# A change to a kernel

A Trainium2 kernel in raw Bass. Each change is traced through the code before it is run; then its result is given, and at the end why.

## The inputs

From the reference program:

~~~python
kernel_name = 'mk_flamingo_gated_d1_seqx_r8_9073a9'
~~~

The reference program's inputs, by name, type and shape:

~~~text
x: float32 [32, 64, 512]
ctx_4096: float32 [32, 64, 512]
g_xattn: float32 [1]
g_ffn: float32 [1]
L0_xattn_Wq: float32 [4096, 512]
L0_xattn_Wk: float32 [1024, 512]
L0_xattn_Wv: float32 [1024, 512]
L0_xattn_Wd: float32 [512, 4096]
L0_ffn_gate_w: float32 [1792, 512]
L0_ffn_gate_su: float32 [1792, 4]
L0_ffn_gate_sv: float32 [4, 512]
L0_ffn_up_w: float32 [1792, 512]
L0_ffn_up_su: float32 [1792, 4]
L0_ffn_up_sv: float32 [4, 512]
L0_ffn_down_w: float32 [512, 1792]
L0_ffn_down_su: float32 [512, 4]
L0_ffn_down_sv: float32 [4, 1792]
~~~

## The kernel

This version passes the check below. Parts that the changes do not touch are left out, as marked.

~~~python
from contextlib import ExitStack
import concourse.bass as bass
from concourse import mybir
F32 = mybir.dt.float32
F32R = mybir.dt.float32r
ALU = mybir.AluOpType
ACT = mybir.ActivationFunctionType
AX = mybir.AxisListType
P = 128
B, S, D = 32, 64, 512
T = B * S
TT = T // P
KC = D // P
HKV, G, DK = 8, 4, 128
C = 256
NCH = T // C
CB = C // S
CT = C // P
NU = HKV * NCH
# ... lines 20 to 29 stand in the diff
EPS = 1e-5
NB = 2
# ... lines 32 to 37 stand in the diff
def flamingo(nc, es, x, ctx_t, g_xattn, g_ffn, w1, wq, wd, wf, sf_l, sf_r, out):
    base = 16512
    def at(kib, name, shape, dt=F32):
        return nc.alloc_sbuf_tensor_at(name, shape, dt, offset=base + int(kib * 1024))
    def sem(name):
        return es.enter_context(nc.semaphore(name))
    def f32(ap):
        return ap.bitcast(F32)
    kd = nc.dram_tensor("k_scratch", [HKV, NCH, P, C], F32).ap()
    vd = nc.dram_tensor("v_scratch", [HKV, NCH, P, CT, DK], F32).ap()
    qd = nc.dram_tensor("q_scratch", [HKV, NCH, P, 2, CB, 2, S], F32).ap()
    ed = nc.dram_tensor("ffn_eff_scratch", [NP, P, D], F32).ap()
# ... lines 50 to 52 left out
    tg = at(1.25, "tg", [P, 2])
# ... lines 54 to 77 left out
    wq_raw = [at(135, "wq_raw0", [P, 2, D]), at(139, "wq_raw1", [P, 2, D])]
# ... lines 79 to 82 left out
    s1 = at(193, "s1", [P, BT])
    s5 = at(195, "s5", [P, BT])
    t1 = at(197, "t1", [P, BT])
    t2 = at(199, "t2", [P, BT])
    er_raw = [at(7, "er_raw0", [P, D]), at(205, "er_raw1", [P, D])]
    el_raw = [at(9, "el_raw0", [P, P]), at(207, "el_raw1", [P, P])]
    e_raw = at(161, "e_raw", [P, D])
    e_eff = at(19, "e_eff", [P, D])
    er = at(21, "er", [P, D], F32R)
    el = at(2, "el", [P, P], F32R)
    q_sb = [at(3, "q_sb0", [P, 2, CB, 2, S]), at(7, "q_sb1", [P, 2, CB, 2, S])]
    X = at(23, "X", [P, TT, D])
# ... lines 95 to 118 stand in the diff
    d_c0, d_c, d_g, d_x = sem("d_c0"), sem("d_c"), sem("d_g"), sem("d_x")
    d_ko = [sem(f"d_ko{n}") for n in range(4)]
    d_vo = [sem(f"d_vo{n}") for n in range(2)]
    d_wq = [sem(f"d_wq{n}") for n in range(2)]
    d_qo = [sem(f"d_qo{n}") for n in range(2)]
    d_e, d_eo, d_lr = sem("d_e"), sem("d_eo"), sem("d_lr")
    d_X, d_wd, d_out = sem("d_X"), sem("d_wd"), sem("d_out")
# ... lines 126 to 155 stand in the diff
    APPLY = {3 * n + 1: 4 + n for n in range(4)}
    COLUMNS = {3 * n + 2: 4 + n for n in range(4)}
    X_HI = {3 * n + 3: 4 + n for n in range(4)}
    X_LO = {3 * n + 4: 4 + n for n in range(4)}
    WD_FIRST = range(24, 28)
# ... lines 161 to 166 stand in the diff
    @block.sync
    def _(sp):
        def load_c(c):
            sp.wait_ge(a_chi, c)
# ... lines 171 to 184 left out
        def load_w1(part):
            i, j = W1_PARTS[part]
            sp.dma_start(w1_raw[:, i:j, :], w1[i:j].rearrange("n p d -> p n d")).then_inc(d_w1[part], 16)
# ... lines 188 to 225 left out
        def load_q_k(u):
            g, c = second(u)
            last = (c // 4) * NHP + 2 * g + 1
# ... lines 229 to 243 left out
        for part in range(1, 5):
            load_w1(part)
        load_c(1)
        for part in range(5, len(W1_PARTS)):
# ... lines 248 to 284 left out
        for q in range(NQ):
# ... lines 286 to 292 left out
            if q in range(NHP + 1, NHP + 5):
                n = q - NHP - 1
                sp.dma_start(X[:, 4 * n:4 * n + 4, :], x[4 * n:4 * n + 4].rearrange("n p d -> p n d")).then_inc(d_X, 16)
            if q == NHP + 5:
                sp.wait_ge(v_xlo, 8)
                for n in range(4):
                    sp.wait_ge(d_ko[n], 16 * NCH)
                for n in range(2):
                    sp.wait_ge(d_vo[n], 16 * NCH)
# ... lines 302 to 312 stand in the diff
            if i + 2 < NU:
                load_q_k(i + 2)
            if 2 <= i + 1 < NU:
                load_v(i + 1)
            if i == NU - 8:
                sp.wait_ge(g_wd, G * HKV)
# ... lines 319 to 339 stand in the diff
            n = 0
            for (ah, al), (bh, bl) in pairs:
                for a, b in ((ah, bh), (ah, bl), (al, bh)):
                    last = pe.matmul(to, a, b, start=(start and n == 0), stop=(stop and n == 3 * len(pairs) - 1),
                                     skip_group_check=onto)
                    n += 1
            return last
        def keys(c):
# ... lines 348 to 351 left out
            for h in range(HKV):
                to = bank[(h // 2) % 2][:, (h % 2) * C:(h % 2 + 1) * C]
# ... lines 354 to 359 left out
                if c == 0 and h == 0:
# ... lines 361 to 363 left out
                    last = three_pass(to, pairs[2:], start=False)
                else:
                    last = three_pass(to, pairs)
                if h % 2:
                    last.then_inc(p_k, 1)
        def values(c):
            p = c % 2
            for n in range(4):
                half, t = n // 2, n % 2
# ... lines 373 to 381 left out
        def columns(m):
            for p in range(2):
# ... lines 384 to 386 left out
                for k in range(KC):
                    last = pe.transpose(bank[4 + p][:, k * P:(k + 1) * P], x_st[:, p, k * P:(k + 1) * P], ident[:, :])
# ... lines 389 to 407 left out
        def product(q, n, to, a, b, onto=False):
            blk, p = q // NHP, q % 2
# ... lines 410 to 442 left out
        def scores(u):
# ... lines 444 to 447 left out
            for cb in range(CB):
                for ep in range(2):
                    n = 4 * (cb // 2) + 2 * ep + cb % 2
                    last = pe.matmul(bank[6][:, n * S:(n + 1) * S],
# ... lines 452 to 454 left out
        def prob_transposes(u):
# ... lines 456 to 460 left out
            for t in range(CT):
                for ep in range(2):
                    last = pe.transpose(bank[7][:, (2 * t + ep) * P:(2 * t + ep + 1) * P],
# ... lines 464 to 466 left out
        def weighted_values(u):
            pe.wait_ge(a_pt, u + 1)
            pe.wait_ge(d_v[u % 2], 16 * (u // 2 + 1))
            if u:
                pe.wait_ge(v_o, 2 * u)
            else:
                pe.wait_ge(a_xt, 16)
            for t in range(CT):
                for b in range(2):
                    rows = slice(b * S, (b + 1) * S)
                    last = pe.matmul(bank[4 + b][:, t * 256:(t + 1) * 256], v_sb[u % 2][rows, t, :],
                                     pt[rows, t, :], start=True, stop=True)
            last.then_inc(p_o, 1)
        def output(u, t):
            par, ob = (u // NCH) % 2, u % 2
            if t == 0:
                pe.wait_ge(a_o, 2 * u + 2)
                pe.wait_ge(v_o, 2 * u + 2)
                pe.wait_ge(g_wd, 4 * (u // NCH) + 4)
                pe.wait_ge(a_wd, 4 * (u // NCH) + 4)
            if u:
                pe.wait_ge(v_y, 2 * u + t - 1)
# ... lines 489 to 495 stand in the diff
            for p in range(2):
                pe.wait_ge(g_xn, 2 * m + p + 1)
                for k in range(KC):
                    last = pe.transpose(bank[banks[p]][:, k * P:(k + 1) * P], xn2[:, p, k * P:(k + 1) * P], ident[:, :])
                last.then_inc(p_xt2, 1)
        for q in range(NQ - 1):
# ... lines 502 to 571 stand in the diff
            a.wait_ge(d_c, 16 * (c + 1))
            if c >= 2:
                a.wait_ge(p_v, 4 * (c - 1))
            a.activation(c_hi[c % 2][:, :, :], c_raw[:, :, :], ACT.Copy).then_inc(a_chi, 1)
        def keys_out(c):
            for n in range(4):
# ... lines 578 to 582 left out
                a.activation(k_st[:, 2 * n:2 * n + 2, :], bank[n % 2][:, :].rearrange("p (h t) -> p h t", h=2),
                             ACT.Copy).then_inc(a_k, 1)
        def x_columns(m):
# ... lines 586 to 588 left out
            a.activation(xb[:, 1:3, :, :], bank[4][:, :].rearrange("p (n k t) -> p n k t", n=2, k=2),
                         ACT.Copy).then_inc(a_xt, 1)
            a.wait_ge(p_xt, 2 * m + 2)
            a.activation(xb[:, 0:4:3, :, :], bank[5][:, :].rearrange("p (n k t) -> p n k t", n=2, k=2),
                         ACT.Copy).then_inc(a_xt, 1)
        def x_hi(m):
            blk, s = m // 4, m % 4
# ... lines 596 to 646 left out
        def output_hi(g, e):
            if e == 0:
                a.wait_ge(d_wd, 16 * (g + 1))
                if g >= 2:
                    a.wait_ge(p_y, 2 * NCH * (g - 1))
# ... lines 652 to 654 left out
            a.activation(wd_hi[g % 2][:, e, :], wd_raw[:, e, :], ACT.Copy).then_inc(a_wd, 1)
# ... lines 656 to 658 left out
        def probs_out(u):
# ... lines 660 to 662 left out
            a.activation(pt[:, :, :].rearrange("p t k -> p (t k)"), bank[7][:, :], ACT.Copy).then_inc(a_pt, 1)
        def out_hi(u):
            a.wait_ge(p_o, u + 1)
            if u >= 2:
                a.wait_ge(p_y, 2 * u - 2)
            for b in range(2):
# ... lines 669 to 702 stand in the diff
            if n == 1:
                a.wait_ge(d_c, 16)
                a.activation(c_hi[0][:, 2:, :], c_raw[:, 2:, :], ACT.Copy).then_inc(a_chi, 1)
            a.wait_ge(d_w1[n // 2 + 1 if n else 0], 16)
            a.activation(wk_hi[:, n, :, :].rearrange("p k d -> p (k d)"), w1_raw[:, n, :], ACT.Copy).then_inc(a_w1, 1)
# ... lines 708 to 712 left out
        a.activation(tg[:, :], graw[:, :], ACT.Tanh).then_inc(a_tanh, 1)
# ... lines 714 to 723 left out
        for q in range(NQ):
            quad(q)
            if q in WD_FIRST:
                if q == WD_FIRST[0]:
# ... lines 728 to 762 stand in the diff
            part = slice(2 * half, 2 * half + 2)
            v.wait_ge(a_chi if half else a_c0, 1)
            v.tensor_tensor(c_lo[0][:, part, :], c_raw[:, part, :], f32(c_hi[0][:, part, :]),
                            ALU.subtract).then_inc(c_split if half else v_c0, 1)
        def values_out(c):
            for n in range(4):
                half, t = n // 2, n % 2
                v.wait_ge(p_v, 4 * c + n + 1)
                if c:
                    v.wait_ge(d_vo[half], 16 * c)
                v.tensor_copy(v_st[:, half, :, t, :],
                              bank[2 + t][:, :].rearrange("p (h d) -> p h d", h=4)).then_inc(v_v, 1)
                if n == 1 and c >= E_FROM:
                    lr_lo(2 * (c - E_FROM) + 1)
        def ln_stats(n, rows):
# ... lines 778 to 780 left out
            v.tensor_tensor(mean[:, :], bn[:, :, 1], bn[:, :, 4], ALU.add).then_inc(v_ln, 1)
            v.tensor_tensor(half_gap[:, :], bn[:, :, 1], bn[:, :, 4], ALU.subtract).then_inc(v_ln, 1)
            v.tensor_tensor(veps[:, :], bn[:, :, 2], bn[:, :, 5], ALU.add).then_inc(v_ln, 1)
# ... lines 784 to 800 left out
        def x_lo(m):
            blk, s = m // 4, m % 4
# ... lines 803 to 807 left out
            cols = slice(s * P, (s + 1) * P)
# ... lines 809 to 824 left out
        def quad(q):
# ... lines 826 to 850 left out
            to = q_st[q % 2]
# ... lines 852 to 872 left out
        def normalised(u):
            v.wait_ge(a_exp, u + 1)
            v.tensor_reduce(row_sum[:, :], prob[:, :, :], AX.X, ALU.add).then_inc(v_sum, 1)
# ... lines 876 to 878 left out
            v.tensor_tensor(prob[:, :, :], prob[:, :, :],
                            row_inv[:, :].rearrange("p (n o) -> p n o", o=1).broadcast_to(rows),
                            ALU.mult).then_inc(v_p, 1)
        def out_lo(u):
            if u >= 2:
                v.wait_ge(p_y, 2 * u - 2)
            if u == 1:
                v.wait_ge(d_eo, 16 * NP)
            for b in range(2):
                v.wait_ge(a_o, 2 * u + b + 1)
                lo, hi = (o[:, :, :].rearrange("p e (t b s) -> p b t e s", t=CT, b=2)[:, b]
                          for o in (o_lo[u % 2], o_hi[u % 2]))
                v.tensor_tensor(lo, bank[4 + b][:, :].rearrange("p (t e s) -> p t e s", t=CT, e=G), f32(hi),
                                ALU.subtract).then_inc(v_o, 1)
        def add_to_x(u, t):
            v.wait_ge(p_y, 2 * u + t + 1)
# ... lines 895 to 929 stand in the diff
        c0_lo(0)
        for n in range(HKV):
            if n == 1:
                c0_lo(1)
            v.wait_ge(a_w1, n + 1)
            v.tensor_tensor(wk_lo[:, n, :, :].rearrange("p k d -> p (k d)"), w1_raw[:, n, :],
                            f32(wk_hi[:, n, :, :]).rearrange("p k d -> p (k d)"), ALU.subtract).then_inc(v_wk, 1)
        for n in range(2 * KC):
            half, k = n // KC, n % KC
            v.wait_ge(d_w1[(HKV + n) // 2 + 1], 16)
            v.tensor_copy(wv_hi[:, half, k, :], w1_raw[:, HKV + n, :]).then_inc(v_wvh, 1)
            v.wait_ge(v_wvh, n + 1)
            v.tensor_tensor(wv_lo[:, half, k, :], w1_raw[:, HKV + n, :], f32(wv_hi[:, half, k, :]),
                            ALU.subtract).then_inc(v_wv, 1)
# ... lines 944 to 955 left out
        for q in range(NQ):
            quad(q)
            if q == NQ - 2:
# ... lines 959 to 966 stand in the diff
            if i < NU:
                masked_minus_max(i)
            if i <= NU:
# ... lines 970 to 989 stand in the diff
        g.memset(mask2[:, :, :], 0.0).then_inc(g_const, 1)
        g.memset(neg_half[:, :], -0.5).then_inc(g_const, 1)
        g.wait_ge(g_const, 3)
# ... lines 993 to 996 left out
        def c_lo_of(c):
# ... lines 998 to 1000 left out
            g.tensor_tensor(c_lo[c % 2][:, :, :], c_raw[:, :, :], f32(c_hi[c % 2][:, :, :]),
                            ALU.subtract).then_inc(c_split, 1)
        def ln_pow(n):
            g.wait_ge(v_eps, n + 1)
            g.tensor_tensor(rstd[:, :], veps[:, :], neg_half[:, :], ALU.pow).then_inc(g_pow, 1)
        def x_sums(m):
            g.wait_ge(a_xt, 2 * m + 2)
            g.tensor_tensor(xb[:, 4], xb[:, 0], xb[:, 1], ALU.subtract).then_inc(g_t, 1)
            g.tensor_tensor(xb[:, 6], xb[:, 3], xb[:, 0], ALU.subtract).then_inc(g_t, 1)
            g.wait_ge(g_t, 4 * m + 1)
            g.tensor_tensor(xb[:, 5], xb[:, 3], xb[:, 4], ALU.subtract).then_inc(g_t, 1)
            g.wait_ge(g_t, 4 * m + 3)
            g.tensor_tensor(xb[:, 7], xb[:, 5], xb[:, 2], ALU.subtract).then_inc(g_t, 1)
        def left_sums(q):
# ... lines 1015 to 1022 left out
            a11, a12 = wq_raw[p][:, 0, :D // 2], wq_raw[p][:, 0, D // 2:]
            a21, a22 = wq_raw[p][:, 1, :D // 2], wq_raw[p][:, 1, D // 2:]
            to = [ws[p][:, n, :, :].rearrange("p k d -> p (k d)") for n in range(4)]
            g.tensor_tensor(to[0], a21, a22, ALU.add).then_inc(g_s, 1)
            g.tensor_tensor(to[2], a11, a21, ALU.subtract).then_inc(g_s, 1)
            g.wait_ge(g_s, 4 * q + 1)
            g.tensor_tensor(to[1], to[0], a11, ALU.subtract).then_inc(g_s, 1)
            g.wait_ge(g_s, 4 * q + 3)
            g.tensor_tensor(to[3], a12, to[1], ALU.subtract).then_inc(g_s, 1)
        def left_lo(q):
            p = q % 2
            raws = (wq_raw[p][:, 0, :], wq_raw[p][:, 1, D // 2:], ws[p][:, :, :, :].rearrange("p n k d -> p (n k d)"))
            for n, (part, raw) in enumerate(zip((slice(0, 2), slice(2, 3), slice(3, 7)), raws)):
                g.wait_ge(a_wa, 3 * q + n + 1)
                g.tensor_tensor(wa_lo[p][:, part, :, :].rearrange("p n k d -> p (n k d)"), raw,
                                f32(wa_hi[p][:, part, :, :]).rearrange("p n k d -> p (n k d)"),
                                ALU.subtract).then_inc(g_wa, 1)
        def output_lo(h, e):
            g.wait_ge(a_wd, 4 * h + e + 1)
            g.tensor_tensor(wd_lo[h % 2][:, e, :], wd_raw[:, e, :], f32(wd_hi[h % 2][:, e, :]),
                            ALU.subtract).then_inc(g_wd, 1)
        def apply2(m):
            g.wait_ge(g_pow, 8 + m + 1)
            if m:
                g.wait_ge(p_xt2, 2 * m)
# ... lines 1048 to 1064 stand in the diff
            if c + 1 < NCH:
                c_lo_of(c + 1)
            if 3 <= c <= 6:
                x_sums(c - 3)
            if 2 <= c <= 5:
                ln_pow(c - 2)
# ... lines 1071 to 1073 left out
        for q in range(NQ):
# ... lines 1075 to 1077 left out
                left_sums(q + 2)
            if q in STATS:
                ln_pow(STATS[q])
            if q in COLUMNS:
# ... lines 1082 to 1100 stand in the diff
    from concourse.bass_utils import run_bass_kernel_spmd
    a = {k: np.asarray(v) for k, v in inputs.items()}
    K4 = lambda w: w.reshape(KC, P, -1)
    wk = K4(a["L0_xattn_Wk"].T).reshape(KC, P, HKV, DK).transpose(2, 1, 0, 3).reshape(HKV, P, D)
    wv = K4(a["L0_xattn_Wv"].T).reshape(KC, P, 2, 512).transpose(2, 0, 1, 3).reshape(2 * KC, P, 512)
    wq = K4(a["L0_xattn_Wq"].T).reshape(KC, P, HKV, G, DK).transpose(2, 1, 3, 0, 4).reshape(HKV, P, G * D)
    wd = a["L0_xattn_Wd"].T.reshape(HKV, G, DK, D).transpose(0, 2, 1, 3).reshape(HKV, P, G * D)
    ctx = a["ctx_4096"].reshape(NCH, C, KC, P).transpose(0, 3, 2, 1)
    up = [K4(a[f"L0_ffn_{n}_w"].T).reshape(KC, P, NJ, P).transpose(2, 1, 0, 3).reshape(NJ, P, D) for n in ("gate", "up")]
    down = a["L0_ffn_down_w"].T.reshape(NJ, P, D)
    wf = np.stack([*up, down], 1).reshape(NP, P, D)
    su, sv = ({n: a[f"L0_ffn_{n}_{x}"] for n in ("gate", "up", "down")} for x in ("su", "sv"))
    left, right = np.zeros((NJ, 3, 4, 32, P), np.float32), np.zeros((NJ, 3, 4, 32, KC, P), np.float32)
    for n, name in enumerate(("gate", "up", "down")):
        for s in range(KC):
            rows = slice(R * s, R * s + R)
# ... lines 1117 to 1133 left out
~~~

## The check

Each version is built for the chip and then run in the instruction-level simulator with its race detector on. The run must end, and the outputs must be finite and agree with the reference within bounds. A version can fail by a data race, a semaphore race, a deadlock, NaN or inf, wrong values, a read of memory that it has not written, or a refusal by the build. The simulator fills memory that was never written with NaN and refuses most reads of bytes that still belong to an earlier tile.

## Change 1, to the kernel above

~~~diff
--- before.py
+++ after.py
@@ -20,10 +20,6 @@
 I = 1792
 NJ = I // P
 NP = 3 * NJ
-FC = 512
-NFC = T // FC
-FT = FC // P
-NIG = NJ // 2
 R = 4
 SCALE = float(DK) ** -0.5
 MASKED = -3.0e38
@@ -32,6 +28,7 @@
 BT = T // (2 * NB)
 NHP = HKV * G // 2
 NQ = NB * NHP
+NF = NB * NJ
 def bass_flamingo_gated_block(nc, x, ctx_t, g_xattn, g_ffn, w1, wq, wd, wf, sf_l, sf_r, out):
     with ExitStack() as es:
         flamingo(nc, es, x, ctx_t, g_xattn, g_ffn, w1, wq, wd, wf, sf_l, sf_r, out)
@@ -95,24 +92,31 @@
     wd_raw = at(55, "wd_raw", [P, G, D])
     wd_hi = [at(63, "wd_hi0", [P, G, D], F32R), at(159, "wd_hi1", [P, G, D], F32R)]
     wd_lo = [at(71, "wd_lo0", [P, G, D], F32R), at(167, "wd_lo1", [P, G, D], F32R)]
-    xt_hi = at(79, "xt_hi", [P, KC, T], F32R)
-    xt_lo = at(111, "xt_lo", [P, KC, T], F32R)
-    xn2 = at(143, "xn2", [P, 2, D])
     k_sb = [at(11, "k_sb0", [P, C]), at(12, "k_sb1", [P, C])]
     v_sb = [at(13, "v_sb0", [P, CT, DK]), at(14, "v_sb1", [P, CT, DK])]
     prob = at(15, "prob", [P, CB * G // 2, S])
     pt = at(17, "pt", [P, CT, G * S])
     o_hi = [at(147, "o_hi0", [P, G, C], F32R), at(151, "o_hi1", [P, G, C], F32R)]
     o_lo = [at(155, "o_lo0", [P, G, C], F32R), at(19, "o_lo1", [P, G, C], F32R)]
-    gu_hi = [at(175, "gu_hi0", [P, 2, KC, P], F32R), at(179, "gu_hi1", [P, 2, KC, P], F32R)]
-    gu_lo = [at(183, "gu_lo0", [P, 2, KC, P], F32R), at(187, "gu_lo1", [P, 2, KC, P], F32R)]
-    dn_hi = [at(191, "dn_hi0", [P, D], F32R), at(193, "dn_hi1", [P, D], F32R)]
-    dn_lo = [at(195, "dn_lo0", [P, D], F32R), at(197, "dn_lo1", [P, D], F32R)]
-    f_raw = [at(199, "f_raw0", [P, 3, D]), at(55, "f_raw1", [P, 3, D])]
-    d_hi = [at(63, "d_hi0", [P, FC], F32R), at(65, "d_hi1", [P, FC], F32R)]
-    d_lo = [at(67, "d_lo0", [P, FC], F32R), at(69, "d_lo1", [P, FC], F32R)]
-    s_sb = [at(71, "s_sb0", [P, FC]), at(73, "s_sb1", [P, FC])]
-    d_sb = [at(75, "d_sb0", [P, FC]), at(77, "d_sb1", [P, FC])]
+    xn2 = at(135, "xn2", [P, 2, D])
+    xb2 = at(139, "xb2", [P, 8, 2, P])
+    x2_hi = [at(79, "x2_hi0", [P, 4, 7, 2, P], F32R), at(147, "x2_hi1", [P, 4, 7, 2, P], F32R)]
+    x2_lo = [at(107, "x2_lo0", [P, 4, 7, 2, P], F32R), at(55, "x2_lo1", [P, 4, 6, 2, P], F32R)]
+    x2_lo_last = at(203, "x2_lo_last", [P, 4, 1, 2, P], F32R)
+    wf_hi = at(175, "wf_hi", [P, 7, 2, P], F32R)
+    wf_lo = at(182, "wf_lo", [P, 7, 2, P], F32R)
+    f_raw = at(189, "f_raw", [P, 2, D])
+    fs = at(193, "fs", [P, 4, 2, P])
+    dn_raw = at(197, "dn_raw", [P, D])
+    dn_hi = at(199, "dn_hi", [P, D], F32R)
+    dn_lo = at(201, "dn_lo", [P, D], F32R)
+    d_hi = [at(kib, f"d_hi{n}", [P, 2, BT], F32R) for n, kib in enumerate((3, 168, 135))]
+    d_lo = [at(kib, f"d_lo{n}", [P, 2, BT], F32R) for n, kib in enumerate((7, 73, 139))]
+    f1 = at(11, "f1", [P, BT])
+    f5 = at(13, "f5", [P, BT])
+    ft1 = at(15, "ft1", [P, BT])
+    ft2 = at(17, "ft2", [P, BT])
+    silu = [at(19, "silu0", [P, BT]), at(77, "silu1", [P, BT])]
     bank = [es.enter_context(nc.psum_tensor(f"bank{i}", [P, 512], F32)) for i in range(8)]
     W1_PARTS = [(0, 1), (1, 2)] + [(n, n + 2) for n in range(2, HKV + 2 * KC, 2)]
     d_w1 = [sem(f"d_w1_{n}") for n in range(len(W1_PARTS))]
@@ -126,30 +130,31 @@
     d_q = [sem(f"d_q{n}") for n in range(2)]
     d_k = [sem(f"d_k{n}") for n in range(2)]
     d_v = [sem(f"d_v{n}") for n in range(2)]
-    d_f = [sem(f"d_f{n}") for n in range(2)]
+    d_f, d_dn = sem("d_f"), sem("d_dn")
     g_const, g_pow, c_split, v_c0 = sem("g_const"), sem("g_pow"), sem("c_split"), sem("v_c0")
     g_t, g_s, g_wa, g_wd, g_xn = sem("g_t"), sem("g_s"), sem("g_wa"), sem("g_wd"), sem("g_xn")
-    g_f = [sem(f"g_f{n}") for n in range(2)]
+    g_t2, g_fs, g_fw, g_dn, g_c22 = sem("g_t2"), sem("g_fs"), sem("g_fw"), sem("g_dn"), sem("g_c22")
     p_k, p_v, p_xt, p_e = sem("p_k"), sem("p_v"), sem("p_xt"), sem("p_e")
     p_p = {n: sem(f"p_p{n}") for n in range(1, 8)}
     p_s, p_pt, p_o, p_y = sem("p_s"), sem("p_pt"), sem("p_o"), sem("p_y")
-    p_g = [sem(f"p_g{n}") for n in range(2)]
-    p_d, p_yf, p_xt2 = sem("p_d"), sem("p_yf"), sem("p_xt2")
+    p_f = {n: sem(f"p_f{n}") for n in range(1, 8)}
+    p_yf, p_xt2 = sem("p_yf"), sem("p_xt2")
     a_c0, a_chi, a_k, a_w1, a_tanh = sem("a_c0"), sem("a_chi"), sem("a_k"), sem("a_w1"), sem("a_tanh")
     a_xt, a_xhi, a_wa, a_s1, a_s5, a_c11 = (sem("a_xt"), sem("a_xhi"), sem("a_wa"), sem("a_s1"), sem("a_s5"),
                                             sem("a_c11"))
     a_lr, a_wd, a_exp, a_pt, a_o, a_xt2 = (sem("a_lr"), sem("a_wd"), sem("a_exp"), sem("a_pt"), sem("a_o"),
                                            sem("a_xt2"))
-    a_f = [sem(f"a_f{n}") for n in range(2)]
-    a_s, a_d = sem("a_s"), sem("a_d")
+    a_x2hi, a_fw, a_dn, a_f1, a_f5, a_silu, a_d = (sem("a_x2hi"), sem("a_fw"), sem("a_dn"), sem("a_f1"),
+                                                   sem("a_f5"), sem("a_silu"), sem("a_d"))
     v_const, v_wk, v_wvh, v_wv, v_v = sem("v_const"), sem("v_wk"), sem("v_wvh"), sem("v_wv"), sem("v_v")
     v_bn, v_ln, v_eps, v_xn, v_xlo = sem("v_bn"), sem("v_ln"), sem("v_eps"), sem("v_xn"), sem("v_xlo")
     v_t1, v_t2, v_c22, v_c21, v_c12 = sem("v_t1"), sem("v_t2"), sem("v_c22"), sem("v_c21"), sem("v_c12")
     v_lr, v_e = sem("v_lr"), sem("v_e")
     v_add, v_max, v_sub, v_sum, v_inv, v_p = (sem("v_add"), sem("v_max"), sem("v_sub"), sem("v_sum"),
                                               sem("v_inv"), sem("v_p"))
-    v_o, v_y, v_xt2 = sem("v_o"), sem("v_y"), sem("v_xt2")
-    v_m, v_d, v_yf = sem("v_m"), sem("v_d"), sem("v_yf")
+    v_o, v_y, v_x2s, v_x2lo = sem("v_o"), sem("v_y"), sem("v_x2s"), sem("v_x2lo")
+    v_f1, v_f2, v_f21, v_f12, v_m, v_d, v_yf = (sem("v_f1"), sem("v_f2"), sem("v_f21"), sem("v_f12"), sem("v_m"),
+                                                sem("v_d"), sem("v_yf"))
     E_KV = NP - NQ
     E_FROM = NCH - E_KV // 2
     STATS = {3 * n: 4 + n for n in range(4)}
@@ -161,6 +166,12 @@
     def wq_pair(q):
         n = q % NHP
         return n // 2, n % 2
+    ROWS2 = {0: 4, 1: 5, 2: 6, 4: 7}
+    COLUMNS2 = {n + 1: m for n, m in ROWS2.items()}
+    def d_buffer(n):
+        return 0 if n % 2 == 0 else 1 if n < 5 else 2
+    def ffn_tile(n, k):
+        return 2 * (4 * (n // NJ) + k % 4) + k // 4
     def second(u):
         return u // NCH, u % NCH
     block = es.enter_context(nc.Block())
@@ -302,11 +313,15 @@
                 for u in range(2):
                     load_q_k(u)
                     load_v(u)
-        def load_f(ig, t):
-            if ig:
-                sp.wait_ge(g_f[t], 3 * ig)
-            sp.dma_start(f_raw[t][:, :, :],
-                         ed[3 * (2 * ig + t):3 * (2 * ig + t) + 3].rearrange("n p d -> p n d")).then_inc(d_f[t], 16)
+        def load_f(n):
+            j = n % NJ
+            if n:
+                sp.wait_ge(g_fw, 3 * n)
+            sp.dma_start(f_raw[:, :, :], ed[3 * j:3 * j + 2].rearrange("n p d -> p n d")).then_inc(d_f, 16)
+        def load_down(n):
+            if n:
+                sp.wait_ge(g_dn, n)
+            sp.dma_start(dn_raw[:, :], ed[3 * (n % NJ) + 2]).then_inc(d_dn, 16)
         for i in range(NU):
             if i % NCH == 2 and i // NCH + 1 < HKV:
                 load_wd(i // NCH + 1)
@@ -319,21 +334,21 @@
                 sp.wait_ge(d_eo, 16 * NP)
                 for n in range(2):
                     sp.wait_ge(d_qo[n], 16 * NQ // 2)
-                for t in range(2):
-                    load_f(0, t)
-        for ig in range(1, NIG):
-            for t in range(2):
-                load_f(ig, t)
-        for n in range(TT):
-            sp.wait_ge(v_yf, FT * (NIG - 1) * NFC + n + 1)
-            if n < TT - FT:
-                if n % FT == FT - 1:
-                    c = n // FT
-                    sp.dma_start(out[FT * c:FT * c + FT].rearrange("n p d -> p n d"),
-                                 X[:, FT * c:FT * c + FT, :]).then_inc(d_out, 16)
-            else:
-                sp.dma_start(out[n], X[:, n, :]).then_inc(d_out, 16)
-        sp.wait_ge(d_out, 16 * (NFC - 1 + FT))
+                load_f(0)
+                load_down(0)
+        for n in range(1, NF):
+            load_f(n)
+            if n >= 2:
+                load_down(n - 1)
+            if n == NJ + 2:
+                sp.wait_ge(v_yf, 8 * NJ)
+                sp.dma_start(out[:TT // 2].rearrange("n p d -> p n d"), X[:, :TT // 2, :]).then_inc(d_out, 16)
+        load_down(NF - 1)
+        for k in range(8):
+            sp.wait_ge(v_yf, 8 * (NF - 1) + k + 1)
+            t = ffn_tile(NF - 1, k)
+            sp.dma_start(out[t], X[:, t, :]).then_inc(d_out, 16)
+        sp.wait_ge(d_out, 16 * 9)
     @block.tensor
     def _(pe):
         def three_pass(to, pairs, start=True, stop=True, onto=False):
@@ -489,7 +504,7 @@
             else:
                 pe.wait_ge(a_c11, NQ)
                 pe.wait_ge(v_t2, NQ)
-            three_pass(bank[t][:, :],
+            three_pass(bank[t if u < NU - 1 else 4 + t][:, :],
                        [((o_hi[ob][:, e, t * P:(t + 1) * P], o_lo[ob][:, e, t * P:(t + 1) * P]),
                          (wd_hi[par][:, e, :], wd_lo[par][:, e, :])) for e in range(G)]).then_inc(p_y, 1)
         def columns2(m, banks):
@@ -502,70 +517,92 @@
             quad(q)
         scores(0)
         quad(NQ - 1)
-        for i in range(1, NU + 2):
+        for i in range(1, NU + 1):
             if i >= 2:
                 output(i - 2, 0)
             if i <= NU:
                 prob_transposes(i - 1)
             if i < NU:
                 scores(i)
-            if 60 <= i:
+            if 60 <= i < 64:
                 if i == 60:
                     pe.wait_ge(v_c12, NQ)
                     pe.wait_ge(v_c21, NQ)
                 else:
-                    pe.wait_ge(v_xt2, 2 * (i - 60))
+                    pe.wait_ge(a_xt2, 2 * (i - 60))
                 columns2(i - 60, (2, 3))
             if i <= NU:
                 weighted_values(i - 1)
             if i >= 2:
                 output(i - 2, 1)
-        def gate_or_up(u, t, n):
-            ig, c = u // NFC, u % NFC
-            if ig == 0:
-                pe.wait_ge(a_xt2, FT * (c + 1))
-                pe.wait_ge(v_xt2, FT * (c + 1))
-            pe.wait_ge(a_f[t], 3 * ig + 2)
-            pe.wait_ge(g_f[t], 3 * ig + 2)
-            if u:
-                pe.wait_ge(v_m, 2 * u + t - 1)
-            cols = slice(c * FC, (c + 1) * FC)
-            return three_pass(bank[2 * (1 - t) + n][:, :],
-                              [((gu_hi[t][:, n, k, :], gu_lo[t][:, n, k, :]), (xt_hi[:, k, cols], xt_lo[:, k, cols]))
-                               for k in range(KC)])
-        def gate_up(u, t):
-            gate_or_up(u, t, 0)
-            gate_or_up(u, t, 1).then_inc(p_g[t], 1)
-        def down(u, t):
-            pe.wait_ge(a_f[t], 3 * (u // NFC) + 3)
-            pe.wait_ge(g_f[t], 3 * (u // NFC) + 3)
-            pe.wait_ge(v_d, 2 * u + t + 1)
-            for n in range(FT):
-                if t == 0 and u:
-                    pe.wait_ge(v_yf, FT * (u - 1) + n + 1)
-                for k, (a, w) in enumerate(((d_hi, dn_hi), (d_hi, dn_lo), (d_lo, dn_hi))):
-                    last = pe.matmul(bank[4 + n][:, :], a[t][:, n * P:(n + 1) * P], w[t][:, :],
-                                     start=(t == 0 and k == 0), stop=(t == 1 and k == 2))
-                if t == 1:
-                    last.then_inc(p_yf, 1)
-            if t == 0:
-                last.then_inc(p_d, 1)
-        pe.wait_ge(v_xt2, 12)
-        gate_up(0, 0)
-        columns2(6, (4, 5))
-        pe.wait_ge(v_y, 2 * NU)
-        gate_up(0, 1)
-        columns2(7, (6, 7))
-        gate_up(1, 0)
-        pe.wait_ge(v_xt2, TT)
-        for u in range(NIG * NFC):
-            if u >= 1:
-                if u >= 2:
-                    gate_up(u, 0)
-                down(u - 1, 1)
-                gate_up(u, 1)
-            down(u, 0)
-        down(NIG * NFC - 1, 1)
+        def ffn_product(n, number, to, a, b, onto=False):
+            blk = n // NJ
+            lo = x2_lo_last[:, :, 0] if blk == 1 and b == 6 else x2_lo[blk][:, :, b]
+            three_pass(bank[to][:, :].rearrange("p (s t) -> p s t", s=4),
+                       [((wf_hi[:, a, k, :], wf_lo[:, a, k, :]), (x2_hi[blk][:, :, b, k, :], lo[:, :, k, :]))
+                        for k in range(2)], start=not onto, onto=onto).then_inc(p_f[number], 1)
+        def gate_up(n):
+            if n % NJ == 0:
+                pe.wait_ge(a_x2hi, 4 * (n // NJ + 1))
+                pe.wait_ge(v_x2lo, 4 if n == 0 else 12)
+            pe.wait_ge(a_fw, 3 * n + 1)
+            pe.wait_ge(g_fw, 3 * n + 1)
+            if n:
+                pe.wait_ge(a_silu, 2 * n - 1)
+            else:
+                pe.wait_ge(v_y, 2 * (NU - 1))
+            ffn_product(n, 1, 0, 0, 0)
+            pe.wait_ge(a_fw, 3 * n + 3)
+            pe.wait_ge(g_fw, 3 * n + 3)
+            if n:
+                pe.wait_ge(v_f2, n)
+            ffn_product(n, 6, 1, 4, 4)
+            if n:
+                pe.wait_ge(v_f12, n)
+            else:
+                pe.wait_ge(a_xt2, 8)
+            ffn_product(n, 5, 2, 3, 3)
+            if n:
+                pe.wait_ge(v_f21, n)
+            ffn_product(n, 4, 3, 2, 6)
+            if n in COLUMNS2:
+                if n == 1:
+                    pe.wait_ge(v_y, 2 * NU)
+                else:
+                    pe.wait_ge(v_yf, 8 * (n - 1))
+                columns2(COLUMNS2[n], (4, 5))
+            pe.wait_ge(a_f1, n + 1)
+            ffn_product(n, 2, 0, 1, 1, onto=True)
+            pe.wait_ge(v_f1, n + 1)
+            ffn_product(n, 7, 1, 5, 5, onto=True)
+            pe.wait_ge(a_f5, n + 1)
+            ffn_product(n, 3, 2, 6, 2, onto=True)
+        def down(n):
+            pe.wait_ge(a_dn, n + 1)
+            pe.wait_ge(g_dn, n + 1)
+            pe.wait_ge(v_d, 2 * n + 2)
+            b = d_buffer(n)
+            if n + 1 in COLUMNS2:
+                pe.wait_ge(a_xt2, 2 * COLUMNS2[n + 1] + 2)
+            for k in range(8):
+                half, cols = k // 4, slice(k % 4 * P, (k % 4 + 1) * P)
+                if 8 * n + k >= 4:
+                    pe.wait_ge(v_yf, 8 * n + k - 3)
+                elif k >= 2:
+                    pe.wait_ge(v_add if k == 2 else a_pt, NU)
+                to = bank[4 + k % 4][:, :]
+                pe.matmul(to, d_hi[b][:, half, cols], dn_hi[:, :], start=True, stop=False)
+                pe.matmul(to, d_hi[b][:, half, cols], dn_lo[:, :], start=False, stop=False)
+                pe.matmul(to, d_lo[b][:, half, cols], dn_hi[:, :], start=False, stop=True).then_inc(p_yf, 1)
+        gate_up(0)
+        for t in range(2):
+            output(NU - 1, t)
+        gate_up(1)
+        down(0)
+        for n in range(2, NF):
+            gate_up(n)
+            down(n - 1)
+        down(NF - 1)
     @block.scalar
     def _(a):
         def chi(c):
@@ -669,34 +706,83 @@
                 a.activation(o_hi[u % 2][:, :, :].rearrange("p e (t b s) -> p b t e s", t=CT, b=2)[:, b],
                              bank[4 + b][:, :].rearrange("p (t e s) -> p t e s", t=CT, e=G),
                              ACT.Copy).then_inc(a_o, 1)
-        def columns2_hi(m, banks):
-            for p in range(2):
-                tile = 2 * m + p
-                a.wait_ge(p_xt2, tile + 1)
-                a.activation(xt_hi[:, :, tile * P:(tile + 1) * P],
-                             bank[banks[p]][:, :].rearrange("p (k t) -> p k t", k=KC), ACT.Copy).then_inc(a_xt2, 1)
-        def gate_up_hi(ig, t):
-            a.wait_ge(d_f[t], 16 * (ig + 1))
-            if ig:
-                a.wait_ge(p_g[t], NFC * ig)
-            for n in range(2):
-                a.activation(gu_hi[t][:, n, :, :].rearrange("p k d -> p (k d)"), f_raw[t][:, n, :],
-                             ACT.Copy).then_inc(a_f[t], 1)
-        def down_done(u, t):
-            a.wait_ge(p_d if t == 0 else p_yf, u if t == 0 else FT * u)
-        def down_hi(ig, t):
-            if ig:
-                down_done(NFC * ig, t)
-            a.activation(dn_hi[t][:, :], f_raw[t][:, 2, :], ACT.Copy).then_inc(a_f[t], 1)
-        def silu_and_hi(u, t):
-            a.wait_ge(p_g[t], u + 1)
-            if u:
-                a.wait_ge(v_m, 2 * u + t - 1)
-            a.activation(s_sb[t][:, :], bank[2 * (1 - t)][:, :], ACT.Silu).then_inc(a_s, 1)
-            a.wait_ge(v_m, 2 * u + t + 1)
-            if u:
-                down_done(u, t)
-            a.activation(d_hi[t][:, :], d_sb[t][:, :], ACT.Copy).then_inc(a_d, 1)
+        def x2_columns(m, banks):
+            a.wait_ge(p_xt2, 2 * m + 1)
+            if m:
+                a.wait_ge(v_x2lo, m if m <= 4 else 2 * m - 4)
+            a.activation(xb2[:, 1:3, :, :], bank[banks[0]][:, :].rearrange("p (n k t) -> p n k t", n=2, k=2),
+                         ACT.Copy).then_inc(a_xt2, 1)
+            a.wait_ge(p_xt2, 2 * m + 2)
+            a.activation(xb2[:, 0:4:3, :, :], bank[banks[1]][:, :].rearrange("p (n k t) -> p n k t", n=2, k=2),
+                         ACT.Copy).then_inc(a_xt2, 1)
+        def x2_hi_of(m):
+            blk, s = m // 4, m % 4
+            if m < 4:
+                a.wait_ge(g_t2, 4 * (m + 1))
+            else:
+                a.wait_ge(v_x2s, 4 * (m - 3))
+            if m == 4:
+                a.wait_ge(p_y, 2 * NU)
+            if m == 7:
+                a.wait_ge(p_yf, 8 * 4)
+            a.activation(x2_hi[blk][:, s].rearrange("p n k t -> p (n k) t"),
+                         xb2[:, 1:8, :, :].rearrange("p n k t -> p (n k) t"), ACT.Copy).then_inc(a_x2hi, 1)
+        def gate_up_hi(n, part):
+            if part == 0:
+                a.wait_ge(d_f, 16 * (n + 1))
+                if n:
+                    a.wait_ge(p_f[2], n)
+                a.activation(wf_hi[:, 0:2, :, :].rearrange("p n k d -> p (n k d)"), f_raw[:, 0, :],
+                             ACT.Copy).then_inc(a_fw, 1)
+            if part == 1:
+                if n:
+                    a.wait_ge(p_f[4], n)
+                a.activation(wf_hi[:, 2, :, :].rearrange("p k d -> p (k d)"), f_raw[:, 1, D // 2:],
+                             ACT.Copy).then_inc(a_fw, 1)
+            if part == 2:
+                if n:
+                    a.wait_ge(p_f[3], n)
+                a.wait_ge(g_fs, 4 * (n + 1))
+                a.activation(wf_hi[:, 3:7, :, :], fs[:, :, :, :], ACT.Copy).then_inc(a_fw, 1)
+        def down_hi(n):
+            a.wait_ge(d_dn, 16 * (n + 1))
+            if n:
+                a.wait_ge(p_yf, 8 * n)
+            a.activation(dn_hi[:, :], dn_raw[:, :], ACT.Copy).then_inc(a_dn, 1)
+        def d_hi_of(n, half):
+            a.wait_ge(v_m, 2 * n + half + 1)
+            if n >= 2:
+                a.wait_ge(p_yf, 8 * (n - 1))
+            if n == 5:
+                a.wait_ge(v_x2lo, 12)
+            a.activation(d_hi[d_buffer(n)][:, half, :], (f5 if half else f1)[:, :], ACT.Copy).then_inc(a_d, 1)
+        def ffn(n):
+            a.wait_ge(p_f[1], n + 1)
+            if n:
+                a.wait_ge(v_d, 2 * n - 1)
+            a.activation(f1[:, :], bank[0][:, :], ACT.Copy).then_inc(a_f1, 1)
+            if n in COLUMNS2:
+                x2_columns(COLUMNS2[n], (4, 5))
+            a.wait_ge(p_f[5], n + 1)
+            if n:
+                a.wait_ge(v_d, 2 * n)
+            a.activation(f5[:, :], bank[2][:, :], ACT.Copy).then_inc(a_f5, 1)
+            a.wait_ge(p_f[2], n + 1)
+            if n:
+                a.wait_ge(v_m, 2 * n - 1)
+            a.activation(silu[n == 0][:, :], bank[0][:, :], ACT.Silu).then_inc(a_silu, 1)
+            if n + 1 < NF:
+                gate_up_hi(n + 1, 0)
+                gate_up_hi(n + 1, 1)
+            if n in COLUMNS2:
+                x2_hi_of(COLUMNS2[n])
+            d_hi_of(n, 0)
+            if n + 1 < NF:
+                gate_up_hi(n + 1, 2)
+            a.wait_ge(v_f12, n + 1)
+            a.activation(ft1[:, :], ft1[:, :], ACT.Silu).then_inc(a_silu, 1)
+            d_hi_of(n, 1)
+            down_hi(n)
         a.wait_ge(d_c0, 16)
         a.activation(c_hi[0][:, :2, :], c_raw[:, :2, :], ACT.Copy).then_inc(a_c0, 1)
         for n in range(HKV):
@@ -728,35 +814,23 @@
                     a.wait_ge(p_p[3], NHP)
                 output_hi(0, q - WD_FIRST[0])
         exponentials(0)
-        for i in range(1, NU + 2):
+        for i in range(1, NU + 1):
             if i <= NU:
                 probs_out(i - 1)
                 out_hi(i - 1)
             if i < NU:
                 exponentials(i)
-            if 60 <= i:
-                columns2_hi(i - 60, (2, 3))
+            if 60 <= i < 64:
+                x2_columns(i - 60, (2, 3))
+                x2_hi_of(i - 60)
             g, e = i // NCH + 1, i % NCH - 3
             if g < HKV and 0 <= e < G:
                 output_hi(g, e)
             if i == NU - 4:
-                a.wait_ge(p_y, 2 * NCH * (HKV - 1))
-                for t in range(2):
-                    gate_up_hi(0, t)
-                for t in range(2):
-                    down_hi(0, t)
-        silu_and_hi(0, 0)
-        columns2_hi(6, (4, 5))
-        silu_and_hi(0, 1)
-        columns2_hi(7, (6, 7))
-        for u in range(1, NIG * NFC):
-            ig, c = u // NFC, u % NFC
-            for t in range(2):
-                silu_and_hi(u, t)
-                if c == 0:
-                    down_hi(ig, t)
-                if c == NFC - 1 and ig + 1 < NIG:
-                    gate_up_hi(ig + 1, t)
+                for part in range(3):
+                    gate_up_hi(0, part)
+        for n in range(NF):
+            ffn(n)
     @block.vector
     def _(v):
         def c0_lo(half):
@@ -895,35 +969,63 @@
             if u == 0 and t == 0:
                 v.wait_ge(d_X, 64)
             to = X[:, CT * (u % NCH) + t, :]
-            v.scalar_tensor_tensor(to, bank[t][:, :], tg[:, 0:1], to, ALU.mult, ALU.add).then_inc(v_y, 1)
+            v.scalar_tensor_tensor(to, bank[t if u < NU - 1 else 4 + t][:, :], tg[:, 0:1], to, ALU.mult, ALU.add).then_inc(v_y, 1)
         def stats2(m):
             v.wait_ge(v_y, 2 * (NU - NCH + m) + 2)
             if m:
                 v.wait_ge(g_xn, 2 * m)
             ln_stats(8 + m, lambda p: X[:, 2 * m + p, :])
-        def columns2_lo(m, banks):
-            for p in range(2):
-                tile = 2 * m + p
-                cols = slice(tile * P, (tile + 1) * P)
-                v.wait_ge(a_xt2, tile + 1)
-                v.tensor_tensor(xt_lo[:, :, cols], bank[banks[p]][:, :].rearrange("p (k t) -> p k t", k=KC),
-                                f32(xt_hi[:, :, cols]), ALU.subtract).then_inc(v_xt2, 1)
-        def down_done(u, t):
-            v.wait_ge(p_d if t == 0 else p_yf, u if t == 0 else FT * u)
-        def gated(u, t):
-            v.wait_ge(a_s, 2 * u + t + 1)
-            if u:
-                v.wait_ge(v_d, 2 * u + t - 1)
-            v.tensor_tensor(d_sb[t][:, :], bank[2 * (1 - t) + 1][:, :], s_sb[t][:, :], ALU.mult).then_inc(v_m, 1)
-            v.wait_ge(a_d, 2 * u + t + 1)
-            if u:
-                down_done(u, t)
-            v.tensor_tensor(d_lo[t][:, :], d_sb[t][:, :], f32(d_hi[t][:, :]), ALU.subtract).then_inc(v_d, 1)
-        def add_ffn(u):
-            for n in range(FT):
-                v.wait_ge(p_yf, FT * u + n + 1)
-                to = X[:, FT * (u % NFC) + n, :]
-                v.scalar_tensor_tensor(to, bank[4 + n][:, :], tg[:, 1:2], to, ALU.mult, ALU.add).then_inc(v_yf, 1)
+        def x2_sums(m):
+            n = 4 * (m - 4)
+            v.wait_ge(a_xt2, 2 * m + 2)
+            v.tensor_tensor(xb2[:, 4], xb2[:, 0], xb2[:, 1], ALU.subtract).then_inc(v_x2s, 1)
+            v.tensor_tensor(xb2[:, 6], xb2[:, 3], xb2[:, 0], ALU.subtract).then_inc(v_x2s, 1)
+            v.wait_ge(v_x2s, n + 1)
+            v.tensor_tensor(xb2[:, 5], xb2[:, 3], xb2[:, 4], ALU.subtract).then_inc(v_x2s, 1)
+            v.wait_ge(v_x2s, n + 3)
+            v.tensor_tensor(xb2[:, 7], xb2[:, 5], xb2[:, 2], ALU.subtract).then_inc(v_x2s, 1)
+        def x2_lo_of(m):
+            blk, s = m // 4, m % 4
+            v.wait_ge(a_x2hi, m + 1)
+            for to, part in [(x2_lo[0], slice(0, 7))] if blk == 0 else [(x2_lo[1], slice(0, 6)),
+                                                                        (x2_lo_last, slice(6, 7))]:
+                v.tensor_tensor(to[:, s].rearrange("p n k t -> p (n k) t"),
+                                xb2[:, 1 + part.start:1 + part.stop, :, :].rearrange("p n k t -> p (n k) t"),
+                                f32(x2_hi[blk][:, s, part]).rearrange("p n k t -> p (n k) t"),
+                                ALU.subtract).then_inc(v_x2lo, 1)
+        def ffn_sums(n):
+            v.wait_ge(p_f[6], n + 1)
+            v.wait_ge(a_f1, n + 1)
+            if n:
+                v.wait_ge(v_m, 2 * n)
+            v.tensor_tensor(ft1[:, :], bank[1][:, :], f1[:, :], ALU.add).then_inc(v_f1, 1)
+        def gated(n):
+            v.wait_ge(p_f[7], n + 1)
+            if n:
+                v.wait_ge(g_c22, n)
+            v.tensor_tensor(ft2[:, :], bank[1][:, :], f1[:, :], ALU.add).then_inc(v_f2, 1)
+            v.wait_ge(v_f2, n + 1)
+            v.tensor_tensor(f1[:, :], ft2[:, :], bank[3][:, :], ALU.subtract).then_inc(v_f21, 1)
+            v.wait_ge(v_f21, n + 1)
+            v.wait_ge(a_silu, 2 * n + 1)
+            v.tensor_tensor(f1[:, :], f1[:, :], silu[n == 0][:, :], ALU.mult).then_inc(v_m, 1)
+            v.wait_ge(p_f[3], n + 1)
+            v.tensor_tensor(ft1[:, :], bank[2][:, :], ft1[:, :], ALU.add).then_inc(v_f12, 1)
+        def d_lo_of(n, half):
+            v.wait_ge(a_d, 2 * n + half + 1)
+            if n >= 2:
+                v.wait_ge(p_yf, 8 * (n - 1))
+            v.tensor_tensor(d_lo[d_buffer(n)][:, half, :], (f5 if half else f1)[:, :], f32(d_hi[d_buffer(n)][:, half, :]),
+                            ALU.subtract).then_inc(v_d, 1)
+        def gated_second(n):
+            v.wait_ge(a_silu, 2 * n + 2)
+            v.wait_ge(g_c22, n + 1)
+            v.tensor_tensor(f5[:, :], f5[:, :], ft1[:, :], ALU.mult).then_inc(v_m, 1)
+        def add_ffn(n, tiles):
+            for k in tiles:
+                v.wait_ge(p_yf, 8 * n + k + 1)
+                to = X[:, ffn_tile(n, k), :]
+                v.scalar_tensor_tensor(to, bank[4 + k % 4][:, :], tg[:, 1:2], to, ALU.mult, ALU.add).then_inc(v_yf, 1)
         v.wait_ge(g_const, 6)
         for n in range(2):
             v.tensor_copy(mask[n * S:(n + 1) * S, :], mask2[n * S:(n + 1) * S, n, :]).then_inc(v_const, 1)
@@ -959,8 +1061,8 @@
                 masked_minus_max(0)
         v.wait_ge(a_tanh, 1)
         normalised(0)
-        for i in range(1, NU + 2):
-            if 59 <= i:
+        for i in range(1, NU + 1):
+            if 59 <= i < 63:
                 stats2(i - 59)
             if i >= 2:
                 add_to_x(i - 2, 0)
@@ -970,20 +1072,32 @@
                 out_lo(i - 1)
             if i < NU:
                 normalised(i)
-            if 60 <= i:
-                columns2_lo(i - 60, (2, 3))
+            if 60 <= i < 64:
+                x2_lo_of(i - 60)
             if i >= 2:
                 add_to_x(i - 2, 1)
-        stats2(7)
-        gated(0, 0)
-        columns2_lo(6, (4, 5))
-        gated(0, 1)
-        columns2_lo(7, (6, 7))
-        for u in range(1, NIG * NFC):
-            gated(u, 0)
-            add_ffn(u - 1)
-            gated(u, 1)
-        add_ffn(NIG * NFC - 1)
+        for n in range(NF):
+            ffn_sums(n)
+            if n in COLUMNS2:
+                x2_sums(COLUMNS2[n])
+            gated(n)
+            if n == 0:
+                for t in range(2):
+                    add_to_x(NU - 1, t)
+            if n >= 2:
+                add_ffn(n - 1, range(4))
+            if n in COLUMNS2:
+                x2_lo_of(COLUMNS2[n])
+            d_lo_of(n, 0)
+            gated_second(n)
+            if n >= 2:
+                add_ffn(n - 1, (4, 5))
+            d_lo_of(n, 1)
+            if n >= 1:
+                add_ffn(n - 1, (6, 7) if n >= 2 else range(8))
+            if n in ROWS2:
+                stats2(ROWS2[n])
+        add_ffn(NF - 1, range(8))
     @block.gpsimd
     def _(g):
         g.memset(ident[:, :], 0.0).then_inc(g_const, 1)
@@ -1048,17 +1162,54 @@
             for p in range(2):
                 g.tensor_scalar(xn2[:, p, :], X[:, 2 * m + p, :], mean[:, p:p + 1], rstd[:, p:p + 1], ALU.subtract,
                                 ALU.mult).then_inc(g_xn, 1)
-        def ffn_lo(ig):
-            for t in range(2):
-                for n in range(2):
-                    g.wait_ge(a_f[t], 3 * ig + n + 1)
-                    g.tensor_tensor(gu_lo[t][:, n, :, :].rearrange("p k d -> p (k d)"), f_raw[t][:, n, :],
-                                    f32(gu_hi[t][:, n, :, :]).rearrange("p k d -> p (k d)"),
-                                    ALU.subtract).then_inc(g_f[t], 1)
-            for t in range(2):
-                g.wait_ge(a_f[t], 3 * ig + 3)
-                g.tensor_tensor(dn_lo[t][:, :], f_raw[t][:, 2, :], f32(dn_hi[t][:, :]),
-                                ALU.subtract).then_inc(g_f[t], 1)
+        def x2_sums(m):
+            g.wait_ge(a_xt2, 2 * m + 2)
+            g.tensor_tensor(xb2[:, 4], xb2[:, 0], xb2[:, 1], ALU.subtract).then_inc(g_t2, 1)
+            g.tensor_tensor(xb2[:, 6], xb2[:, 3], xb2[:, 0], ALU.subtract).then_inc(g_t2, 1)
+            g.wait_ge(g_t2, 4 * m + 1)
+            g.tensor_tensor(xb2[:, 5], xb2[:, 3], xb2[:, 4], ALU.subtract).then_inc(g_t2, 1)
+            g.wait_ge(g_t2, 4 * m + 3)
+            g.tensor_tensor(xb2[:, 7], xb2[:, 5], xb2[:, 2], ALU.subtract).then_inc(g_t2, 1)
+        def ffn_left_sums(n):
+            g.wait_ge(d_f, 16 * (n + 1))
+            if n:
+                g.wait_ge(a_fw, 3 * n)
+                g.wait_ge(g_fw, 3 * n)
+            a11, a12 = f_raw[:, 0, :D // 2], f_raw[:, 0, D // 2:]
+            a21, a22 = f_raw[:, 1, :D // 2], f_raw[:, 1, D // 2:]
+            to = [fs[:, k, :, :].rearrange("p k d -> p (k d)") for k in range(4)]
+            g.tensor_tensor(to[0], a21, a22, ALU.add).then_inc(g_fs, 1)
+            g.tensor_tensor(to[2], a11, a21, ALU.subtract).then_inc(g_fs, 1)
+            g.wait_ge(g_fs, 4 * n + 1)
+            g.tensor_tensor(to[1], to[0], a11, ALU.subtract).then_inc(g_fs, 1)
+            g.wait_ge(g_fs, 4 * n + 3)
+            g.tensor_tensor(to[3], a12, to[1], ALU.subtract).then_inc(g_fs, 1)
+        def ffn_left_lo(n, part):
+            g.wait_ge(a_fw, 3 * n + part + 1)
+            cols, raw = ((slice(0, 2), f_raw[:, 0, :]), (slice(2, 3), f_raw[:, 1, D // 2:]),
+                         (slice(3, 7), fs[:, :, :, :].rearrange("p n k d -> p (n k d)")))[part]
+            g.tensor_tensor(wf_lo[:, cols, :, :].rearrange("p n k d -> p (n k d)"), raw,
+                            f32(wf_hi[:, cols, :, :]).rearrange("p n k d -> p (n k d)"),
+                            ALU.subtract).then_inc(g_fw, 1)
+        def down_lo(n):
+            g.wait_ge(a_dn, n + 1)
+            g.tensor_tensor(dn_lo[:, :], dn_raw[:, :], f32(dn_hi[:, :]), ALU.subtract).then_inc(g_dn, 1)
+        def second_up(n):
+            g.wait_ge(v_f2, n + 1)
+            g.wait_ge(a_f5, n + 1)
+            g.tensor_tensor(f5[:, :], ft2[:, :], f5[:, :], ALU.add).then_inc(g_c22, 1)
+        def ffn(n):
+            if n + 1 < NF:
+                ffn_left_sums(n + 1)
+                ffn_left_lo(n + 1, 0)
+            if n:
+                second_up(n)
+            if n + 1 < NF:
+                ffn_left_lo(n + 1, 1)
+                ffn_left_lo(n + 1, 2)
+            if n == 0:
+                second_up(n)
+            down_lo(n)
         c_lo_of(1)
         c_lo_of(2)
         for c in range(2, NCH):
@@ -1082,19 +1233,24 @@
                 x_sums(COLUMNS[q])
             if q in WD_FIRST:
                 output_lo(0, q - WD_FIRST[0])
-        for i in range(1, NU + 2):
+        for i in range(1, NU + 1):
             h, e = i // NCH + 1, i % NCH - 3
             if h < HKV and 0 <= e < G:
                 output_lo(h, e)
             if i == NU - 4:
-                ffn_lo(0)
-            if 59 <= i:
+                ffn_left_sums(0)
+                for part in range(3):
+                    ffn_left_lo(0, part)
+            if 60 <= i < 64:
+                x2_sums(i - 60)
+            if 59 <= i < 63:
                 ln_pow(8 + i - 59)
                 apply2(i - 59)
-        ln_pow(15)
-        apply2(7)
-        for ig in range(1, NIG):
-            ffn_lo(ig)
+        for n in range(NF):
+            ffn(n)
+            if n in ROWS2:
+                ln_pow(8 + ROWS2[n])
+                apply2(ROWS2[n])
 def kernel(**inputs):
     import numpy as np
     import concourse.bacc as bacc
~~~

### Trace

1. Hunks in order.
- Constants: `FC`, `NFC`, `FT`, `NIG` go; `NF = NB * NJ` = 28 comes (NJ = 14, BT = 512, NU = 64, NCH = 8).
- SBUF: the old FFN buffers go; new `xn2`, `xb2`, `x2_hi/lo`, `x2_lo_last`, `wf_hi/lo`, `f_raw`, `fs`, `dn_*`, three `d_hi/d_lo`, `f1`, `f5`, `ft1`, `ft2`, two `silu`.
- Semaphores: `d_f`, `d_dn`, `p_f[1..7]`, `a_f*`, `v_f*`, `g_f*` replace the old FFN set.
- Tables `ROWS2`, `COLUMNS2` = {1:4, 2:5, 3:6, 5:7}, `d_buffer`, `ffn_tile`.
- Sync: `load_f`, `load_down`, new output stores.
- TensorE: the last `output` moves to banks 4, 5; seven products on banks 0 to 3; `down` on banks 4 to 7.
- ScalarE, VectorE, GpSimd: matching copies, sums, splits and new main loops.

2. Space, in KiB from `base`. `x2_hi0` 79–107, `x2_lo0` 107–135, `xn2` 135–139, `xb2` 139–147, `x2_hi1` 147–175, `wf_hi` 175–182, `wf_lo` 182–189, `f_raw` to 193, `fs` to 197, `dn_*` to 203, `x2_lo_last` 203–207, `x2_lo1` 55–79. The top is 16512 + 207·1024 = 228480 bytes, under 229376 (224 KiB per partition).

3. Aliases inside the FFN. `d_hi[1]` (168–172) lies in `x2_hi1` slice s=3 (168–175). `x2_hi_of(7)` waits `p_yf >= 32`, the end of `down(3)`, the last reader of buffer 1. `d_lo[1]` (73–77) and `silu1` (77–79) lie in `x2_lo1` s=3 (73–79); `x2_lo_of(7)` waits `a_x2hi >= 8`, which follows that same wait. `d_hi[2]`, `d_lo[2]` cover `xn2` and `xb2`; `if n == 5: a.wait_ge(v_x2lo, 12)` orders them behind the last `xb2` read, 4 + 4·2 = 12 increments. `silu[n == 0]` keeps n = 0 off KiB 19, where `o_lo1` still feeds `output(63, t)`. For n = 1 the Silu waits `p_f[2] >= 2`, a matmul issued after `output(63)`, and the Trainium skill, "TensorE: Matmul & The Clock Gate", states that matmuls complete in program order. All four aliases are ordered.

4. `x2_hi1` s=0 (147–154) over `o_hi`: `if m == 4: a.wait_ge(p_y, 2 * NU)`, reached at 128 by `output(63, 1)`. `x2_lo1` starts over `wd_raw` and `wd_hi0`, unused after g = 6 reads and the g = 7 split. Closed.

5. Deadlock in the attention tail? ScalarE at i = 61 waits `v_x2lo >= 1` from VectorE i = 60, which waits `a_x2hi >= 1`, which waits `g_t2 >= 4`. GpSimd at i = 60 runs `x2_sums(0)` before `ln_pow(9)` and needs only `a_xt2 >= 2`. The chain points backward in i. `gate_up(0)` waits `v_y >= 126`, given by `add_to_x(62, 1)` at i = 64.

6. Deadlock in the FFN, n = 0 and 1. `d_hi_of(0, 0)` needs `v_m >= 1` from `gated(0)`; `add_to_x(63)` needs `p_y`, which TensorE gives after `gate_up(0)`. `d_lo_of(0,0)`, `gated_second(0)` and `d_lo_of(0,1)` need `a_d`, `a_silu >= 2`, `g_c22 >= 1`. ScalarE first passes `gate_up_hi(1, 2)` on `g_fs >= 8`; `ffn_left_sums(1)` needs `d_f >= 32`, issued after `g_fw >= 3` from i = 60. GpSimd then does `second_up(0)`, `down_lo(0)` (`a_dn >= 1`), `ln_pow(12)`, `apply2(4)`. `columns2(4)` in `gate_up(1)` waits `g_xn >= 9` and gets it. VectorE `ffn_sums(1)` needs `p_f[6] >= 2`, issued before the transposes. No cycle.

7. n = 5, the tightest trip. TensorE waits `v_yf >= 32` before `columns2(7)`; `add_ffn(3, (6, 7))` at VectorE n = 4 supplies 32. ScalarE waits `v_x2lo >= 10` (after m = 6 at n = 3: 4 + 6). `down(4)` waits `a_xt2 >= 16`, which ScalarE gives early in `ffn(5)`. At n = 2 the wait `v_yf >= 8` is met by `add_ffn(0, range(8))` at n = 1, interleaved with `down(0)` through `v_yf >= k - 3`. Every count is reachable.

8. Banks 4 to 7. `down(0)` k = 0, 1 follow `a_xt2 >= 10`; k = 2 waits `v_add >= 64`, k = 3 `a_pt >= 64`. The `v_add` increments are in lines left out. `columns2(4)` waits `v_y >= 128` before overwriting `output(63)`. `output(63, 0)` waits `a_o`, `v_o >= 128` before writing bank 4; both banks are read by then.

9. Banks 0 to 3. Bank 0: product 1, copy (`a_f1`), product 2 onto it, Silu, next product 1 on `a_silu >= 2n - 1`. Bank 1: `v_f1`, then `v_f2`. Bank 2: `a_f5`, then `v_f12`. Is bank 3 read early in `v.tensor_tensor(f1, ft2, bank[3], subtract)`? It follows `p_f[7] >= n + 1`, and product 4 is issued before product 7. The `onto` products use `start=False` on banks whose bits their own first matmul set; the Trainium skill, "PSUM — Partial Sum Buffer", says engine reads between are allowed when synchronised. Each VectorE op has at most one PSUM input; GpSimd touches only SBUF.

10. Same-engine neighbours. `f1` rewrite in `gated`: `ffn_sums` read it earlier; the write follows `v_f2 >= n + 1`, and `p_f[7]` followed `v_f1`. `ft1` read for `v_f12`: `p_f[7]` orders it after `v_f1`. `ft1` rewrite waits `v_m >= 2n`. `silu0` rewrite waits `v_m >= 2n - 1`. `ft2` rewrite waits `g_c22 >= n`. `x2_sums` op 4 waits n + 3. `X` updates across n: `p_yf` of `down(n)` tile k follows `v_yf >= 8n + k - 3`, above tile k of n − 1. `wf_lo` rewrites follow `a_fw`, which follows `p_f[2]`, `[4]`, `[3]`; slot 6 is read by product 3, slot 5 by product 7, both covered by `p_f[3]`.

11. Values. Slots: `xb2` 1,2 hold tile 0 halves, 0 and 3 tile 1. With A = [gate; up], B11 = slot 1, B21 = slot 2, B12 = slot 0, B22 = slot 3. T1 = B12 − B11 (4), T2 = B22 − T1 (5), T3 = B22 − B12 (6), T4 = T2 − B21 (7). Weights 3..6 are S1, S2, S3, S4. Products: P1 = A11·B11, P2 = A12·B21, P5 = S1·T1, P6 = S2·T2, P7 = S3·T3, P4 = A22·T4, P3 = S4·B22. Gate tile 0 = P1 + P2; gate tile 1 = P3 + P5 + (P6 + P1); up tile 0 = (P6 + P7 + P1) − P4; up tile 1 = `ft2` + P5. This is the Winograd form. `ffn_tile` gives 2(4·blk + s) + half, matching rows 2m + p.

12. Does `stats2` see `X` before FFN adds? Block 0 statistics finish by i = 62; block 1 tiles (8–15) get FFN adds only from n = 14. Stores: tiles 0–7 after `v_yf >= 112`, then eight single stores, 9·16 on `d_out`. `d_f` and `d_dn` each have one DMA in flight, gated by `g_fw` and `g_dn`.

13. Weighing. No printed line gives a fault. The riskiest access is `x2_hi_of(7)` and `x2_lo_of(7)` overwriting `d_hi[1]` and `d_lo[1]`, closed by `a.wait_ge(p_yf, 8 * 4)`. Early writes over earlier-phase buffers at KiB 135–207 rest partly on lines left out, so a race is the remaining risk. The version is expected to pass.

Verdict before the run: it passes the check (chance of passing: 66 in 100).

### Result

The version deadlocked.

~~~text
DeadlockException: Deadlock detected!
simulate(): machine quiescent with 35 timeline(s) still parked — deadlock:
  core 0 I-12056: parked on SemWait { wait: SyncWait { sync_type: semaphore, id: 146, ant_name: Some("g_t2"), wait_mode: sem_ge_imm, wait_value: Some(4), wait_reg: None }, receive_overhead_ns: 8 }
  core 0 I-1285: parked on SemWait { wait: SyncWait { sync_type: semaphore, id: 164, ant_name: Some("p_o"), wait_mode: sem_ge_imm, wait_value: Some(61), wait_reg: None }, receive_overhead_ns: 0 }
  core 0 I-15390: parked on SemWait { wait: SyncWait { sync_type: semaphore, id: 192, ant_name: Some("a_x2hi"), wait_mode: sem_ge_imm, wait_value: Some(1), wait_reg: None }, receive_overhead_ns: 7 }
  core 0 I-17318: parked on SemWait { wait: SyncWait { sync_type: semaphore, id: 193, ant_name: Some("a_fw"), wait_mode: sem_ge_imm, wait_value: Some(1), wait_reg: None }, receive_overhead_ns: 35 }
[cut]
~~~

## Trying a fix

The printed part of the cut message leaves `g_t2` parked at 4, `a_x2hi` at 1 and `a_fw` at 1. All three belong to i = 60. ScalarE has run `x2_columns(0)` and stands in `x2_hi_of(0)`, which waits `g_t2 >= 4`; its `gate_up_hi(0, part)` calls come later in that pass. GpSimd has run `ffn_left_sums(0)` and stands in `ffn_left_lo(0, 0)`, which waits `a_fw >= 1`, the first of those calls; its `x2_sums(0)`, the source of `g_t2`, comes later. VectorE waits behind ScalarE in `x2_lo_of(0)`. The `p_o >= 61` wait is likely a load held up behind them. The two engines hold opposite orders. A repair must make them agree; moving `x2_sums` first on GpSimd suffices, since it needs only `a_xt2 >= 2`. The later `ffn(n)` loops show no such inversion.

~~~diff
--- before.py
+++ after.py
@@ -1238,10 +1238,10 @@
             if h < HKV and 0 <= e < G:
                 output_lo(h, e)
+            if 60 <= i < 64:
+                x2_sums(i - 60)
             if i == NU - 4:
                 ffn_left_sums(0)
                 for part in range(3):
                     ffn_left_lo(0, part)
-            if 60 <= i < 64:
-                x2_sums(i - 60)
             if 59 <= i < 63:
                 ln_pow(8 + i - 59)
~~~

`x2_columns(0)` gives `a_xt2 = 2` from transposes that need only `apply2(0)` of i = 59. GpSimd then raises `g_t2` to 4, ScalarE passes `x2_hi_of(0)` and issues the three weight copies, and `ffn_left_lo(0, part)` follows in the same order. No count or address changes. The recount of the feed-forward loop finds no further cycle. The remaining risk is a race over older buffers, or the `v_add` count, both resting on left-out lines that the deadlock kept hidden. Chance of passing: 77 in 100.

The patched version passed the check.

The run confirms the reordering as a cure; the patched version was not run on a chip. `x2_sums(0)` now precedes the first weight split on GpSimd. Calling `gate_up_hi(0, part)` for all three parts before ScalarE's `x2_hi_of(0)` would also break the cycle. "need only `apply2(0)`" is false: `columns2(0)` also follows waits on `v_c12` and `v_c21`. Placing the `p_o` wait in a load is a guess at left-out lines.

## Why change 1 failed

A wait holds back everything after it on its engine's queue, so two engines that each wait for what the other issues later never move. The program order of the two loops decides the case.

The earlier kernel also had `ffn_lo(0)` at `NU - 4`, waiting on `a_f`. There ScalarE's `columns2_hi(0)` waited only on `p_xt2`, fed by `apply2(0)` one trip before, so nothing pointed back to GpSimd's current trip.

A chip would hang too. The Trainium skill, "Debugging Trainium Hangs", lists unsatisfiable semaphore waits as a cause of hangs.

The trace in hindsight. Step 5 went wrong: "GpSimd at i = 60 runs `x2_sums(0)` before `ln_pow(9)` and needs only `a_xt2 >= 2`." It listed the wait inside `x2_sums` and what follows it, and skipped the block `if i == NU - 4:` that precedes it in the same trip. Evaluating `NU - 4` and writing out trip 60 in order for both engines would have shown the cycle. "The chain points backward in i" is therefore false, since the cycle lies within one trip.

Step 6 took "`g_fw >= 3` from i = 60" as given, but in the failing version those increments never come. Step 7's "Every count is reachable" falls with it there, since the FFN trips are never reached; the patched version reaches them and passes. Step 13's "No printed line gives a fault" is false. Step 2's "The top is 16512 + 207·1024" holds for the new buffers only: `el_raw1` at KiB 207 ends at 228992 bytes, still under the limit, so this has no bearing on the result.

To carry over. When a change adds a cross-engine wait to a pipelined raw Bass loop, turn conditions such as `i == NU - 4` and `60 <= i` into numbers. Write out the shared trip in program order for each engine, counting every wait that stands before the increment being relied on.
